# A change to a kernel

A Trainium2 kernel in raw Bass. Each change is traced through the code before it is run; then its result is given, and at the end why.

## The inputs

From the reference program:

~~~python
kernel_name = 'mk_prb_d1_jaxref_r8_047af4'
~~~

The reference program's inputs, by name, type and shape:

~~~text
L0_attn_x: float32 [2, 1024, 128]
L0_attn_qkv_w: float32 [384, 128]
L0_attn_qkv_b: float32 [384]
L0_attn_out_w: float32 [128, 128]
L0_attn_out_b: float32 [128]
L0_ffn_ew: float32 [6, 3]
L0_ffn_act_w: float32 [6]
L0_ffn_We: float32 [20, 128, 128]
L0_ffn_be: float32 [20, 128]
L0_ffn_Wq: float32 [6, 128, 128]
L0_ffn_Wk: float32 [6, 128, 128]
L0_ffn_Wv: float32 [6, 128, 128]
L0_ffn_Wo: float32 [6, 128, 128]
L0_ffn_ln_g: float32 [128]
L0_ffn_ln_b: float32 [128]
~~~

## The kernel

This version passes the check below. Parts that the changes do not touch are left out, as marked.

~~~python
import concourse.bass as bass
from concourse import mybir
from contextlib import ExitStack
F32 = mybir.dt.float32
BF16 = mybir.dt.bfloat16
ACT = mybir.ActivationFunctionType
ALU = mybir.AluOpType
AX = mybir.AxisListType
D = 128
NB, S = 2, 1024
T = NB * S
TT = T // 128
TB = S // 128
CH = 512
NCH = S // CH
HA, DA = 16, 8
HB, DB = 8, 16
NODES, PREV = 6, 5
UP = 8
RING = 4
STAGES = 4
KROW = 96
MROW = KROW
KALL = KROW + 3
GQ = 256
VW = 32
LROW = 16
SCALE_A, SCALE_B = DA ** -0.5, DB ** -0.5
EPS_A, EPS_B = 1e-5, 1e-6
MASKED = -1e30
Q_ROWS = [(0, 3, 1), (3, 6, 2), (4, 5, 1)]
K_ROWS = [(2, 5, 1), (1, 6, 4), (0, 1, 1)]
def edges():
    first, out = 0, []
    for c in range(NODES):
        n = min(c + 1, PREV)
        out.append(((first + n - 1, first, first + n // 2), (c, c - n + 1, c - n + 1 + n // 2)))
        first += n
    return out
KEY_TILES = {"A": [[0], [1, 7], [2, 6], [3, 5], [4]], "B": [[j] for j in range(TB)]}
N_TILES = {kind: len(KEY_TILES[kind]) for kind in "AB"}
N_PROBS = {"A": 5, "B": 4}
MT_SLOT = {"A": 1, "B": 3}
def key_tiles(kind, i):
    out, at = [], 0
    for j in KEY_TILES[kind][i]:
        q0 = 128 * j if kind == "A" else 0
        out.append((j, at, q0))
        at += S - q0
    return out
def query_tiles(kind, i):
    if kind == "B":
        return [(i, 0, S)]
    return [(TB - 1 - j, at, at + S - q0) for j, at, q0 in key_tiles(kind, i)]
def width(kind, i):
    return query_tiles(kind, i)[-1][2]
def pieces(kind, i):
    return [(lo, min(lo + CH, width(kind, i))) for lo in range(0, width(kind, i), CH)]
def last_tile(kind, g):
    return [j for tiles in KEY_TILES[kind] for j in tiles if kind == "B" or 128 * j < GQ * (g + 1)][-1]
N_PIECES = {k: sum(len(pieces(k, j)) for j in range(N_TILES[k])) for k in "AB"}
NODE_AT = {(4, 1): ("node", 0), (4, 5): ("node", 1)}
PREP_AT = {(4, 7): ("q", 0), (5, 1): ("q", 1), (5, 5): ("k", 0), (5, 7): ("k", 1),
           (6, 1): ("v", 0), (6, 5): ("v", 1)}
PREP_A_AT = {(2, 2): ("q", 0), (3, 2): ("q", 1), (4, 2): ("k", 0), (5, 2): ("k", 1),
             (6, 2): ("v", 0), (6, 4): ("v", 1)}
XA_AT = {(1, 1): ("xa", 0), (1, 5): ("xa", 1), (2, 1): ("xa", 2), (2, 5): ("xa", 3)}
FIN_AT = {(4, 1): ("fin", 0), (4, 5): ("fin", 1)}
START_AT = {(0, 0): ("bias", 1), (0, 1): ("bias", 2), (0, 2): ("bias", 3),
# ... lines 70 to 72 left out
KINDS = ["A0", "AL", "AZ", "B0", "BL", "BE", "T"]
TIMES = {"A0": 1, "AL": NB * HA // UP - 2, "AZ": 1, "B0": 1, "BL": (NODES - 1) * NB, "BE": 1, "T": 1}
EXTRA = {"A0": START_AT, "AL": {}, "AZ": PREP_A_AT, "B0": PREP_AT, "BL": {**NODE_AT, **PREP_AT},
         "BE": {**XA_AT, **FIN_AT}, "T": {}}
PREPARES = ("AZ", "B0", "BL")
CUT_AT = {**{k: {} for k in ("A0", "AL", "BE", "T")}, "AZ": {3: [0], 4: [1], 5: [2], 6: [3]},
          "B0": {5: [0, 1], 6: [2, 3]}, "BL": {5: [0, 1], 6: [2, 3]}}
READ_AT = {"B0": {2: [0], 3: [1]}, "BL": {2: [0]}, "BE": {2: [0]}, "T": {2: [0]}}
SPREAD_AT = {"B0": 4, "BL": 3, "BE": 3, "T": 2}
NORM_AT = {"B0": 7, "BL": 3, "BE": 3}
STEPS = {k: 3 if k == "T" else UP for k in KINDS}
TURNS = {k: N_TILES["A"] if k[0] == "A" else TB for k in KINDS}
def step_at(kind, which, turn):
    if which is None:
        return None
    turns = [0, 2, 3, 5, 6] if which == "A" and kind[0] != "A" else list(range(N_TILES[which]))
    return turns.index(turn) if turn in turns else None
def which_turns(kind):
    return "A" if kind[0] == "A" else "B"
def kind_at(kind, k, lag):
    if k - lag >= 0:
        return None if kind == "T" else kind[0]
    return {"A0": None, "AL": "A", "AZ": "A", "B0": "A", "BL": "B", "BE": "B", "T": "B"}[kind]
class Count:
    def __init__(self, **per):
        self.per = {k: per.get(k, 0) for k in KINDS}
    def before(self, kind, r):
        n = sum(self.per[x] * TIMES[x] for x in KINDS[:KINDS.index(kind)])
        return n + r * self.per[kind] if TIMES[kind] > 1 and self.per[kind] else n
    def after(self, kind, r):
        return self.before(kind, r) + self.per[kind]
def pieces_before(kind, k):
    return sum(N_PIECES[kind_at(kind, u, 2)] for u in range(k) if kind_at(kind, u, 2))
def steps_before(kind, k, lag):
    return sum(N_TILES[kind_at(kind, u, lag)] for u in range(k) if kind_at(kind, u, lag))
PHASES = Count(A0=1, AL=1, AZ=1, B0=1, BL=1, BE=1)
PIECES = Count(**{k: pieces_before(k, STEPS[k]) for k in KINDS})
MAXIMA = Count(**{k: steps_before(k, UP, 0) for k in KINDS if k != "T"})
ADDED = Count(**{k: steps_before(k, STEPS[k], 2) for k in KINDS})
PREPS = Count(AZ=1, B0=1, BL=1)
PREP_STEPS = Count(**{k: len(EXTRA[k]) for k in ("AZ", "B0", "BL")})
NODE_PHASES = Count(BL=1)
NORMS = Count(B0=NB, BL=1, BE=1, T=1)
CUR_COPIES = Count(BL=4)
CUR_FIRST = 2
FINISH = [(0, TB), (TB, TB // 2), (TB + TB // 2, TB // 2)]
N_CONST = 10 + 2 * RING
def added(kind, r, k):
    if k < -3:
        return ADDED.before(kind, r) - (N_TILES[kind_at(kind, 0, 3)] if kind_at(kind, 0, 3) else 0)
    return ADDED.before(kind, r) + steps_before(kind, k + 3, 2)
def piece_no(kind, k, j):
    which = kind_at(kind, k, 2)
    return pieces_before(kind, k) + sum(len(pieces(which, t)) for t in range(j))
def prep_no(kind, what, w):
    return [v for _, v in sorted(EXTRA[kind].items())].index((what, w)) + 1
def dual_attention_kernel(nc, x, w_qk, w_va, w_oa, b_a, out_b, cos, sin, ew, act_w, we_t, we_q,
                          be, wq, wk, wv, wo, ln_g, ln_b, out):
    ctx = ExitStack()
    with ctx:
        def sb(name, shape, dt=F32):
            return ctx.enter_context(nc.sbuf_tensor(name, shape, dt))
        def pb(name, shape, dt=F32):
            return ctx.enter_context(nc.psum_tensor(name, shape, dt))
        def sem(name):
            return ctx.enter_context(nc.semaphore(name))
        qk_dram = {"A": nc.dram_tensor("dram_qk_a", (2, 6, NB * HA * DA, S), BF16).ap(),
                   "B": nc.dram_tensor("dram_qk_b", (2, 6, NB * HB * DB, S), BF16).ap()}
        raw_dram = {"A": nc.dram_tensor("dram_raw_a", (NB * HA, 128, GQ), F32).ap(),
                    "B": nc.dram_tensor("dram_raw_b", (NB * HB, 128, GQ), F32).ap()}
        rec_dram = {"A": nc.dram_tensor("dram_rec_a", (NB, HA, S), F32).ap(),
                    "B": nc.dram_tensor("dram_rec_b", (NB, HB, S), F32).ap()}
        srcT = sb("srcT", [128, NODES * T])
        xtok = sb("xtok", [128, TT * D])
        qs = [sb(f"qs{s}", [128, S], BF16) for s in range(RING)]
        ks = [sb(f"ks{s}", [128, S], BF16) for s in range(RING)]
        vs = [sb(f"vs{s}", [128, TB, VW]) for s in range(RING)]
        probs = [sb(f"probs{s}", [128, S]) for s in range(N_PROBS["B"])]
        vtok_a = sb("vtok_a", [128, TT * D])
        vtok_b = sb("vtok_b", [128, NB * TB * D])
        comp = sb("comp", [128, NODES * 5 * D])
        cur = sb("cur", [128, 4 * D])
# ... lines 155 to 170 left out
        sums = sb("sums", [128, 4 * 64])
        rope = [sb(f"rope{s}", [128, CH]) for s in range(2)]
        ident = sb("ident", [128, 128])
        ident_h = sb("ident_h", [128, 128], BF16)
        mask_q = sb("mask_q", [128, 128], BF16)
        mask_k = sb("mask_k", [128, 128], BF16)
        ones_row = sb("ones_row", [1, 128])
        ewb = sb("ewb", [128, NODES * 3])
        actb = sb("actb", [128, NODES])
        be_sb = sb("be_sb", [128, NODES * 3])
        vbias = sb("vbias", [128, NODES * 3])
        row_o = sb("row_o", [1, 128])
        row_n = sb("row_n", [1, 128])
        lng = sb("lng", [128, D])
        lnb = sb("lnb", [128, D])
        stats = sb("stats", [128, TT * 6])
        mv = sb("mv", [128, TT * 2])
        rstd = sb("rstd", [128, TT])
        power = sb("power", [128, TT])
        zeros = sb("zeros", [128, CH])
        fin = sb("fin", [128, T])
        raw_w = srcT[:, 2 * T:5 * T]
        we_t_sb = raw_w[:, 0:NODES * 3 * D]
        we_q_sb = raw_w[:, NODES * 3 * D:NODES * 4 * D]
        w4_sb = raw_w[:, NODES * 4 * D:NODES * 8 * D]
        xn = fin
        exps = {"B": probs, "A": probs + [rec_b]}
        s1 = [pb(f"s1_{n}", [128, S]) for n in range(2)]
        s2 = [pb(f"s2_{n}", [128, CH]) for n in range(2)]
# ... lines 200 to 208 left out
         rope_full, rope_hi, rope_res, rope_mid, a_low, va_ps, va_sb, comp_ps, comp_sb, wo_ready, bias_ps,
         bias_used, x_ready, cur_ready, s1_ready, max_done,
         max_parts, mt_ready, mrow_sb, s2_ready, exp_done, pv_done, ctx_sb, vs_ready, prep_ps, prep_full,
         parts_done, v_ready, node_ready, vsrc_in, sums_in, ctx_in, rec_ready, rec_out, rec_in, ctx_ready, last_ctx, xa_ps,
         xa_done, fin_ps, fin_sb, fin_stats, fin_pow, out_ready, stored) = [sem(n) for n in sems.split()]
        x_in = [sem(f"x_in{n}") for n in range(NB)]
        qk_in = [sem(f"qk_in{n}") for n in range(RING)]
        mrow_in = [sem(f"mrow_in{n}") for n in range(RING)]
        ctx_out = [sem(f"ctx_out{n}") for n in range(2)]
        written = sem("written")
        a_written = [sem(f"a_written{n}") for n in range(STAGES)]
        half = [s1[n // 2][:, n % 2 * CH:(n % 2 + 1) * CH] for n in range(4)]
        misc_rows = misc[0:3 * TB, 0:64].bitcast(BF16)
        def need(eng, s, value):
            if isinstance(value, int) and value <= 0:
                return
            eng.wait_ge(s, value)
# ... lines 226 to 236 left out
        def head_row(kind, r, k, b):
            if kind[0] == "A" or kind == "B0" and k < 0:
                return {"A0": 0, "AL": r * UP + UP, "AZ": 3 * UP, "B0": 4 * UP}[kind] + k
            here = {"B0": 0, "BL": b * -1 + 1, "BE": 1, "T": 0}[kind]
            other = {"B0": 1, "BL": b, "BE": 0, "T": 1}[kind]
            return here * HB + k if 0 <= k < UP else other * HB + k % UP
        block = ctx.enter_context(nc.Block())
        @block.sync
        def _(sp):
            xt = x.rearrange("(t p) d -> p t d", p=128)
            def load_x(h):
                sp.dma_start(xtok[:, h * S:(h + 1) * S].rearrange("p (t d) -> p t d", d=D),
                             xt[:, h * TB:(h + 1) * TB, :]).then_inc(x_in[h], 16)
# ... lines 250 to 268 left out
            sp.dma_start(lnb[:, :], ln_b.partition_broadcast(128)).then_inc(wb_in, 16)
            def write_parts(which, n, rows, op, w, done, parts_ready, only=(0, 1, 2)):
                for part in only:
                    lo, hi, step = (Q_ROWS, K_ROWS)[op][part]
                    groups = len(range(lo, hi, step))
                    sp.wait_ge(*parts_ready[part])
                    sp.dma_start(qk_dram[which][op, lo:hi:step, rows, w * CH:(w + 1) * CH
                                                ].rearrange("r p s -> p r s"),
                                 parts[n % STAGES][:, part:part + 1, :].broadcast_to([128, groups, CH])
                                 ).then_inc(done, 16)
            def write_a(n, only=(0, 1, 2)):
                b, w, op = n // (2 * NCH), n // 2 % NCH, n % 2
                write_parts("A", n, slice(b * 128, (b + 1) * 128), op, w, a_written[n % STAGES],
                            [(rope_hi, n + 1), (rope_mid, n + 1), (a_low, n + 1)], only)
# ... lines 283 to 290 left out
            def load_unit(kind, r, k, b):
                which = "B" if kind[0] == "B" or (kind, k) == ("AZ", UP) else "A"
                row = 0 if (kind, k) == ("AZ", UP) else head_row(kind, r, k, b)
                dims, slot = (DA, DB)[which == "B"], k % RING
                if k < UP:
                    need(sp, pv_done, added(kind, r, k - RING))
                else:
                    need(sp, written, 4 * 3 * 16 * PREPS.after(kind, r))
                for op, dst in ((0, qs[slot]), (1, ks[slot])):
                    sp.dma_start(dst[0:6 * dims, :],
                                 qk_dram[which][op, :, bass.ds(row * dims, dims), :]
                                 ).then_inc(qk_in[slot], 16)
            sp.wait_ge(dve_const, 3 * RING)
            sp.wait_ge(pool_const, N_CONST)
            load_unit("A0", 0, 0, 0)
            def store(n):
                t0, tiles = FINISH[n]
                sp.wait_ge(out_ready, n + 1)
                sp.dma_start(out.rearrange("(t p) d -> p t d", p=128)[:, t0:t0 + tiles, :],
                             fin[:, t0 * D:(t0 + tiles) * D].rearrange("p (t d) -> p t d", d=D)).then_inc(stored, 16)
            def norm_batches(kind, b):
                return {"B0": [0, 1], "BL": [b], "BE": [0], "T": [1]}.get(kind, [])
            def read_before(kind, r, b, which_of, what):
                which, heads, width = ("A", HA, DA) if kind == "B0" else ("B", HB, DB)
                cols = heads * S // 128
                for n in which_of:
                    batch = norm_batches(kind, b)[n]
                    raw = raw_dram[which][bass.ds(batch * heads, heads), :, :]
                    if what == "sums":
                        sp.dma_start(sums[:, n * cols:(n + 1) * cols],
                                     raw[:, LROW:128:VW, :].rearrange("h g (a n) -> h g a n", n=cols)
                                     ).then_inc(sums_in, 16)
                        continue
                    dst = ctx_a[:, n * S:(n + 1) * S] if which == "A" else ctx_b
                    for g in range(S // GQ):
                        sp.dma_start(dst[:, g * GQ:(g + 1) * GQ], raw[:, g * VW:g * VW + width, :]
                                     ).then_inc(ctx_in, 16)
            def spread_reciprocals(kind, r, b):
                which, heads, width = ("A", HA, DA) if kind == "B0" else ("B", HB, DB)
                cols = heads * S // 128
                sp.wait_ge(rec_ready, NORMS.after(kind, r))
                for n, batch in enumerate(norm_batches(kind, b)):
                    sp.dma_start(rec_dram[which][bass.ds(batch, 1), :, :].rearrange("o h (a n) -> (o h a) n", n=cols),
                                 sums[:, n * cols:(n + 1) * cols]).then_inc(rec_out, 16)
                sp.wait_ge(rec_out, 16 * NORMS.after(kind, r))
                for n, batch in enumerate(norm_batches(kind, b)):
                    dst = table[:, n * S:(n + 1) * S] if which == "A" else rec_b[:, :]
                    src = rec_dram[which][bass.ds(batch, 1), :, :].rearrange("o h n -> (o h) n")
                    sp.dma_start(dst, src.unsqueeze(1).broadcast_to([heads, width, S])).then_inc(rec_in, 16)
            def phase(kind, r, c, b):
                ph = PHASES.before(kind, r)
                for k in range(STEPS[kind]):
                    u = UP * ph + k
                    if k < UP - 1 and kind != "T":
                        load_unit(kind, r, k + 1, b)
                    if kind_at(kind, k, 3):
                        sp.wait_ge(ctx_sb, u - 2)
                        sp.dma_start(raw_dram[kind_at(kind, k, 3)][bass.ds(head_row(kind, r, k - 3, b), 1), :, :
                                                                   ].rearrange("o p n -> (o p) n"),
                                     csb[(k - 3) % 2][:, :]).then_inc(ctx_out[(k - 3) % 2], 16)
                    if k in READ_AT.get(kind, {}):
                        for s in ctx_out if k == 2 else ():
                            sp.wait_ge(s, 16 * (UP // 2) * ph)
                        sp.wait_ge(prep_ps, PREP_STEPS.before(kind, r))
                        if kind == "T":
                            sp.wait_ge(fin_ps, 2)
                        read_before(kind, r, b, READ_AT[kind][k], "sums")
                    if k == SPREAD_AT.get(kind):
                        spread_reciprocals(kind, r, b)
                    if kind_at(kind, k, 1):
                        sp.wait_ge(mrow_sb, u)
                        sp.dma_start(qs[(k - 1) % RING][MROW:KALL, :].rearrange("a (i n) -> a i n", n=128),
                                     mrows[(k - 1) % 2][:, :]).then_inc(mrow_in[(k - 1) % RING], 16)
                    if k in READ_AT.get(kind, {}):
                        read_before(kind, r, b, READ_AT[kind][k], "contexts")
                    if kind == "A0" and 3 <= k < 3 + 2 * NCH:
                        write_a(2 * NCH + k - 3)
                    if kind == "A0" and k == UP - 1:
                        for s in a_written:
                            sp.wait_ge(s, 2 * 3 * 16)
                    if kind in PREPARES and k == 5:
                        need(sp, node_ready, 2 * NODE_PHASES.after(kind, r))
                        need(sp, prep_ps, PREP_STEPS.before(kind, r))
                        sp.dma_start(vsrc[:, :], srcT[:, bass.ds((c + 1) // 2 * T + b * S, S)]
                                     ).then_inc(vsrc_in, 16)
                    for n in CUT_AT[kind].get(k, []):
                        g = 4 * PREPS.before(kind, r) + n
                        write_parts("B", n, bass.ds(b * 128, 128), n // 2, n % 2, written,
                                    [(parts_done, 4 * g + 1), (parts_done, 4 * g + 3), (parts_done, 4 * g + 4)])
                    if k == UP - 1 and kind not in ("BE", "T"):
                        load_unit(kind, r, UP, b)
                    if kind == "T" and k == 1:
                        store(0)
            walk(sp, phase)
            for n in range(1, len(FINISH)):
                store(n)
            sp.wait_ge(stored, 16 * len(FINISH))
            for s in ctx_out:
                sp.wait_ge(s, 16 * UP // 2 * (NB * HA // UP + NODES * NB))
# ... lines 390 to 392 left out
        def _(pool):
            pl = nc.gpsimd
            pl.memset(ident[:, :], 0.0).then_inc(pool_const, 1)
            pl.memset(mask_q[:, :], 0.0).then_inc(pool_const, 1)
            pl.memset(mask_k[:, :], 0.0).then_inc(pool_const, 1)
            pool.wait_ge(pool_const, 3)
            pl.affine_select(out=ident[:, :], in_=ident[:, :], pattern=[[-1, 128]], compare_op=ALU.not_equal,
                             fill=1.0, base=0, channel_multiplier=1).then_inc(pool_const, 1)
            pl.memset(power[:, :], -0.5).then_inc(pool_const, 1)
            pool.wait_ge(pool_const, 5)
            pl.tensor_copy(ident_h[:, :], ident[:, :]).then_inc(pool_const, 1)
            for n in range(NB):
                pool.wait_ge(ln_stats, n + 1)
                pl.tensor_tensor(rstd[:, n * TB:(n + 1) * TB], rstd[:, n * TB:(n + 1) * TB],
                                 power[:, n * TB:(n + 1) * TB], ALU.pow).then_inc(ln_pow, 1)
            pl.affine_select(out=mask_q[:, :], in_=mask_q[:, :], pattern=[[-1, 128]], compare_op=ALU.is_ge,
                             fill=MASKED, base=0, channel_multiplier=1).then_inc(pool_const, 1)
            pl.affine_select(out=mask_k[:, :], in_=mask_k[:, :], pattern=[[1, 128]], compare_op=ALU.is_ge,
                             fill=MASKED, base=0, channel_multiplier=-1).then_inc(pool_const, 1)
            pl.memset(ones_row[:, :], 1.0).then_inc(pool_const, 1)
            pl.memset(zeros[:, :], 0.0).then_inc(pool_const, 1)
            pool.wait_ge(dve_const, 3 * RING)
            for s in range(RING):
                pl.memset(vs[s][:, :, LROW:LROW + 1], 1.0).then_inc(pool_const, 1)
            for s in range(RING):
                pool.wait_ge(pool_const, N_CONST - RING + s)
                pl.memset(ks[s][MROW:128, :], 1.0).then_inc(pool_const, 1)
            pool.wait_ge(pool_const, N_CONST)
            def low_part(n):
                pool.wait_ge(rope_mid, n + 1)
                pl.tensor_tensor(parts[n % STAGES][:, 2, :], full[n % STAGES][:, :], parts[n % STAGES][:, 1, :],
                                 ALU.subtract).then_inc(a_low, 1)
            def deviations(n):
                t0, tiles = FINISH[n]
                pool.wait_ge(fin_stats, n + 1)
                pl.tensor_tensor(rstd[:, t0:t0 + tiles], rstd[:, t0:t0 + tiles], power[:, t0:t0 + tiles], ALU.pow
                                 ).then_inc(fin_pow, 1)
            def rest(n):
                pool.wait_ge(rope_hi, n + 1)
                pl.tensor_tensor(full[n % STAGES][:, :], full[n % STAGES][:, :], parts[n % STAGES][:, 0, :],
                                 ALU.subtract).then_inc(rope_res, 1)
# ... lines 434 to 439 left out
            def phase(kind, r, c, b):
                ph = PHASES.before(kind, r)
                for k in range(STEPS[kind]):
                    u = UP * ph + k
                    if kind_at(kind, k, 1):
                        v, nm, mp = u - 1, neg_max[(k - 1) % 2], mparts[(k - 1) % 2]
                        pool.wait_ge(max_done, MAXIMA.before(kind, r) + (steps_before(kind, k, 0) if k else 0))
                        need(pool, mt_ready, v - 1)
                        pl.tensor_tensor(mp[:, 0:TB], nm[:, :], zeros[:, 0:TB], ALU.add).then_inc(max_parts, 1)
                        pool.wait_ge(max_parts, 4 * v + 1)
                        pl.tensor_tensor(mres[:, :], nm[:, :], mp[:, 0:TB], ALU.subtract).then_inc(max_parts, 1)
                        pool.wait_ge(max_parts, 4 * v + 2)
                        pl.tensor_tensor(mp[:, TB:2 * TB], mres[:, :], zeros[:, 0:TB], ALU.add).then_inc(max_parts, 1)
                        pool.wait_ge(max_parts, 4 * v + 3)
# ... lines 454 to 517 left out
        def _(act):
            def transposed(g):
                act.wait_ge(xt_ps, g + 1)
                nc.scalar.copy(srcT[:, g * CH:(g + 1) * CH], half[g]).then_inc(xt_sb, 1)
            def high_part(n):
                act.wait_ge(rope_full, n + 1)
                need(act, a_written[n % STAGES], 3 * 16 * (n // STAGES))
                nc.scalar.copy(parts[n % STAGES][:, 0, :], full[n % STAGES][:, :]).then_inc(rope_hi, 1)
            def middle_part(n):
                act.wait_ge(rope_res, n + 1)
                nc.scalar.copy(parts[n % STAGES][:, 1, :], full[n % STAGES][:, :]).then_inc(rope_mid, 1)
            def values_a(g):
                act.wait_ge(va_ps, g + 1)
                nc.scalar.copy(vtok_a[:, g * CH:(g + 1) * CH], half[2 + g]).then_inc(va_sb, 1)
            def products(n):
                for w in range(3):
                    act.wait_ge(comp_ps, n + 1)
                    nc.scalar.activation(comp[:, (5 * n + w) * D:(5 * n + w + 1) * D],
                                         half[n % 4][:, w * D:(w + 1) * D], ACT.Copy,
                                         scale=ewb[:, 3 * n + w:3 * n + w + 1]).then_inc(comp_sb, 1)
# ... lines 538 to 552 left out
            def phase(kind, r, c, b):
                ph = PHASES.before(kind, r)
                for k in range(STEPS[kind]):
                    u = UP * ph + k
                    for i in range(TURNS[kind]):
                        if i == MT_SLOT[which_turns(kind)] + 1 and kind_at(kind, k, 1):
                            act.wait_ge(mt_ready, u)
                            need(act, mrow_in[(k - 3) % RING], 16 * (2 * ph + (k - 3) // RING + 1)
                                 if kind_at(kind, k, 3) else 0)
                            nc.scalar.copy(mrows[(k - 1) % 2][:, :], misc_rows).then_inc(mrow_sb, 1)
                        which = kind_at(kind, k, 2)
                        j = step_at(kind, which, i)
                        if j is not None:
                            x0 = PIECES.before(kind, r) + piece_no(kind, k, j)
                            scale = (SCALE_A, SCALE_B)[which == "B"]
                            buf = exps[which][j % N_PROBS[which]]
                            need(act, pv_done, added(kind, r, k - 3) + j - N_PROBS[which] + 1)
                            for n, (lo, hi) in enumerate(pieces(which, j)):
                                bank = (piece_no(kind, k, j) + n) % 2
                                act.wait_ge(s2_ready, x0 + n + 1)
                                nc.scalar.activation(buf[:, lo:hi], s2[bank][:, 0:hi - lo], ACT.Exp,
                                                     scale=scale).then_inc(exp_done, 1)
                        if i == 0 and kind_at(kind, k, 3):
                            act.wait_ge(pv_done, added(kind, r, k - 3))
                            need(act, ctx_out[(k - 3) % 2], 16 * ((UP // 2) * ph + (k - 3) // 2))
                            nc.scalar.copy(csb[(k - 3) % 2][:, :], cps[:, 0:GQ]).then_inc(ctx_sb, 1)
                        if kind == "A0" and 2 <= k < 2 + 2 * NCH and i == 1:
                            high_part(2 * NCH + k - 2)
                        if kind == "A0" and 2 <= k < 2 + 2 * NCH and i == 3:
                            middle_part(2 * NCH + k - 2)
                        done = (k, i - 1) if i else (k - 1, TURNS[kind] - 1)
                        if done in EXTRA[kind]:
                            extra(kind, r, c, b, ph, *EXTRA[kind][done])
            def extra(kind, r, c, b, ph, what, w):
# ... lines 587 to 601 left out
                elif what == "v":
                    act.wait_ge(prep_ps, steps)
                    need(act, vs_ready, UP * ph)
                    nc.scalar.copy(vtok_b[:, bass.ds(b * TB * D + w * CH, CH)], misc[:, :]).then_inc(v_ready, 1)
                elif what == "va":
                    act.wait_ge(va_ps, w + 1)
                    nc.scalar.copy(vtok_a[:, w * CH:(w + 1) * CH], misc[:, :]).then_inc(va_sb, 1)
                elif what == "fin":
                    act.wait_ge(fin_ps, w + 1)
                    nc.scalar.copy(fin[:, w * CH:(w + 1) * CH], misc[:, :]).then_inc(fin_sb, 1)
            walk(act, phase)
            for w in range(NCH):
                act.wait_ge(fin_ps, NCH + w + 1)
                nc.scalar.copy(fin[:, S + w * CH:S + (w + 1) * CH], (misc, s2[0])[w][:, :]).then_inc(fin_sb, 1)
        @block.vector
        def _(dve):
            ve = nc.vector
            order = [0]
            def after(ins):
                order[0] += 1
                ins.then_inc(dve_order, 1)
                dve.wait_ge(dve_order, order[0])
            def moments(src, t0, tiles):
                for t in range(t0, t0 + tiles):
                    last = ve.bn_stats(stats[:, 6 * t:6 * t + 6], src[:, t * D:(t + 1) * D])
                after(last)
                for t in range(t0, t0 + tiles):
                    last = ve.bn_aggr(mv[:, 2 * t:2 * t + 2], stats[:, 6 * t:6 * t + 6])
                after(last)
            for s in range(RING):
                for ring in (qs[s][:, :], ks[s][:, :], vs[s][:, :, :]):
                    ve.memset(ring, 0.0).then_inc(dve_const, 1)
            for n in range(NB):
                dve.wait_ge(x_in[n], 16)
                moments(xtok, n * TB, TB)
                ve.tensor_scalar_add(rstd[:, n * TB:(n + 1) * TB], mv[:, 2 * n * TB + 1:2 * (n + 1) * TB:2], EPS_A
                                     ).then_inc(ln_stats, 1)
            for t in range(TT):
                if t % TB == 0:
                    dve.wait_ge(ln_pow, t // TB + 1)
                ve.tensor_scalar(xn[:, t * D:(t + 1) * D], xtok[:, t * D:(t + 1) * D], mv[:, 2 * t:2 * t + 1],
                                 rstd[:, t:t + 1], ALU.subtract, ALU.mult).then_inc(xn_ready, 1)
            def turn(m, bank):
                n, h = m // 2, m % 2
                w, op = n // 2 % NCH, n % 2
# ... lines 647 to 688 left out
            def last_moments(n):
                t0, tiles = FINISH[n]
                dve.wait_ge(fin_sb, (t0 + tiles) // 4)
                moments(fin, t0, tiles)
                ve.tensor_scalar_add(rstd[:, t0:t0 + tiles], mv[:, 2 * t0 + 1:2 * (t0 + tiles):2], EPS_B
                                     ).then_inc(fin_stats, 1)
# ... lines 695 to 705 left out
            def phase(kind, r, c, b):
                ph = PHASES.before(kind, r)
                if kind == "T":
                    last_moments(0)
                    finish(0)
                for k in range(STEPS[kind]):
                    u = UP * ph + k
                    for i in range(TURNS[kind]):
                        if kind != "T":
                            if i == 0:
                                need(dve, max_parts, 4 * (u - 1))
                            n = steps_before(kind, k, 0) + i
                            dve.wait_ge(s1_ready, MAXIMA.before(kind, r) + n + 1)
                            for t, lo, hi in query_tiles(kind[0], i):
                                last = ve.tensor_reduce(neg_max[k % 2][:, t:t + 1], s1[n % 2][:, lo:hi], AX.X,
                                                        ALU.max, negate=True)
                            last.then_inc(max_done, 1)
                        if NORMS.per[kind] and (k, i) == ((2, 7) if kind == "T" else (SPREAD_AT[kind], 1)):
                            dve.wait_ge(sums_in, 16 * NORMS.after(kind, r))
                            cols = (HA if kind == "B0" else HB) * S // 128
                            for n in range(NORMS.per[kind]):
                                ve.reciprocal(sums[:, n * cols:(n + 1) * cols], sums[:, n * cols:(n + 1) * cols]
                                              ).then_inc(rec_ready, 1)
                        what, g = EXTRA[kind].get((k, i), ("", 0))
                        if what == "bias":
                            biases(g)
                        if what == "rot":
                            turn(g, misc)
                        if what == "xa":
                            dve.wait_ge(x_ready, 1)
                            dve.wait_ge(xa_ps, g + 1)
                            ve.tensor_tensor(xtok[:, g * CH:(g + 1) * CH], misc[:, :], xtok[:, g * CH:(g + 1) * CH],
                                             ALU.add).then_inc(xa_done, 1)
# ... lines 739 to 749 left out
        def _(pe):
            te = nc.tensor
            def mm(dst, lhsT, rhs, start=True, stop=True):
                return te.matmul(dst, lhsT, rhs, start=start, stop=stop)
            pe.wait_ge(pool_const, 4)
            def transposes(batch):
                for t in range(batch * TB, (batch + 1) * TB):
                    pe.wait_ge(xn_ready, t + 1)
                    last = te.transpose(half[t // 4][:, t % 4 * 128:(t % 4 + 1) * 128], xn[:, t * D:(t + 1) * D],
                                        ident[:, :])
                    if t % 4 == 3:
                        last.then_inc(xt_ps, 1)
            def rotate(m, bank):
                chunk, w = m // 4, m % 4
                mm(bank[:, :], w_a[:, w * D:(w + 1) * D], srcT[:, chunk * CH:(chunk + 1) * CH]).then_inc(rot_ps, 1)
            def values_a(g, bank):
                for t in range(4):
                    last = mm(bank[:, t * D:(t + 1) * D], srcT[:, (4 * g + t) * D:(4 * g + t + 1) * D],
                              w_a[:, 4 * D:5 * D])
                last.then_inc(va_ps, 1)
            def products(n):
                need(pe, va_sb, min(n - 1, 2))
                need(pe, comp_sb, 3 * (n - 3))
                for w in range(3):
                    last = mm(half[n % 4][:, w * D:(w + 1) * D], we_t_sb[:, (3 * n + w) * D:(3 * n + w + 1) * D],
                              w4_sb[:, (w * NODES + n) * D:(w * NODES + n + 1) * D])
                last.then_inc(comp_ps, 1)
# ... lines 777 to 818 left out
            def context(which, u, i, k, exp_no):
                pe.wait_ge(exp_done, exp_no)
                if i == 0:
                    need(pe, ctx_sb, u)
                    pe.wait_ge(vs_ready, u + 1)
                for j, at, q0 in key_tiles(which, i):
                    for g in range(q0 // GQ, S // GQ):
                        lo, hi = max(g * GQ, q0), (g + 1) * GQ
                        last = te.matmul(cps[g * VW:(g + 1) * VW, lo - g * GQ:GQ], vs[k % RING][:, j, :],
                                         exps[which][i % N_PROBS[which]][:, at + lo - q0:at + hi - q0],
                                         start=(i == 0), stop=(j == last_tile(which, g)),
                                         tile_position=(0, g * VW))
                last.then_inc(pv_done, 1)
# ... lines 832 to 844 left out
            def bank_free(kind, r, k, i, extra):
                uses = [(u, MT_SLOT[which_turns(kind)], 0, "mt", u) for u in range(STEPS[kind]) if kind_at(kind, u, 1)]
                uses = sorted(uses + [(*at, 1, *v) for at, v in EXTRA[kind].items()])
                n = [x[:3] for x in uses].index((k, i, int(extra)))
                if n:
                    need(pe, *release(kind, r, *uses[n - 1][3:]))
                else:
                    need(pe, mrow_sb, UP * PHASES.before(kind, r) - 1)
            def extra(kind, r, c, b, what, w):
# ... lines 854 to 886 left out
                else:
                    pe.wait_ge(ctx_ready, NORMS.after(kind, r))
                    last_node(0, w, misc, ("skip", "context"))
            def last_node(batch, w, bank, terms):
                at = (5 * (NODES - 1)) * D
                for t in range(4 * w, 4 * w + 4):
# ... lines 893 to 897 left out
                        mm(dst, ones_row[:, :], row_n[:, :], start=False, stop=False)
                    if "context" in terms:
                        last = mm(dst, ctx_b[:, tok], comp[:, at + 3 * D:at + 4 * D], start=False,
                                  stop="skip" in terms or t % 4 == 3)
                if "context" in terms:
                    last.then_inc(fin_ps, 1)
            def phase(kind, r, c, b):
                ph = PHASES.before(kind, r)
                for k in range(STEPS[kind]):
                    u = UP * ph + k
                    which = kind_at(kind, k, 2)
                    for i in range(TURNS[kind]):
                        j = step_at(kind, which, i)
                        if j is not None:
                            q, ky = qs[(k - 2) % RING], ks[(k - 2) % RING]
                            if i == 0:
                                pe.wait_ge(mrow_in[(k - 2) % RING], 16 * (2 * ph + (k - 2) // RING + 1))
                            for n, (lo, hi) in enumerate(pieces(which, j)):
                                x0 = piece_no(kind, k, j) + n
                                bank = s2[x0 % 2]
                                need(pe, exp_done, PIECES.before(kind, r) + x0 - 1)
                                for t, at, q0 in key_tiles(which, j):
                                    first, end = max(lo, at), min(hi, at + S - q0)
                                    if first >= end:
                                        continue
                                    diagonal = which == "A" and first == at
                                    last = mm(bank[:, first - lo:end - lo], ky[0:KALL, t * 128:(t + 1) * 128],
                                              q[0:KALL, q0 + first - at:q0 + end - at], stop=not diagonal)
                                    if diagonal:
                                        last = mm(bank[:, at - lo:at - lo + 128], ident_h[:, :], mask_k[:, :],
                                                  start=False)
                                last.then_inc(s2_ready, 1)
                        if kind != "T":
                            q, ky = qs[k % RING], ks[k % RING]
                            if i == 0:
                                pe.wait_ge(qk_in[k % RING], 32 * (2 * ph + k // RING + 1))
                            n = steps_before(kind, k, 0) + i
                            need(pe, max_done, MAXIMA.before(kind, r) + n - 1)
                            for t, at, end in query_tiles(kind[0], i):
                                for lo, hi in pieces(kind[0], i):
                                    lo, hi = max(lo, at), min(hi, end)
                                    if lo >= hi:
                                        continue
                                    diagonal = kind[0] == "A" and hi == end
                                    last = mm(s1[n % 2][:, lo:hi], q[0:KROW, t * 128:(t + 1) * 128],
                                              ky[0:KROW, lo - at:hi - at], stop=not diagonal)
                                    if diagonal:
                                        last = mm(s1[n % 2][:, end - 128:end], ident_h[:, :], mask_q[:, :],
                                                  start=False)
                            last.then_inc(s1_ready, 1)
                        if i == 0 and kind_at(kind, k, 3):
                            context(kind_at(kind, k, 3), u - 3, N_TILES[kind_at(kind, k, 3)] - 1, k - 3,
                                    PIECES.before(kind, r) + pieces_before(kind, k))
                        elif j:
                            context(which, u - 2, j - 1, k - 2, PIECES.before(kind, r) + piece_no(kind, k, j))
                        if i == MT_SLOT[which_turns(kind)] and kind_at(kind, k, 1):
                            pe.wait_ge(max_parts, 4 * u)
                            bank_free(kind, r, k, i, False)
                            te.transpose(misc_rows, mparts[(k - 1) % 2][:, :], ident_h[:, :]).then_inc(mt_ready, 1)
                        if (k, i) in EXTRA[kind]:
                            bank_free(kind, r, k, i, True)
                            extra(kind, r, c, b, *EXTRA[kind][k, i])
# ... lines 960 to 966 left out
def rotation_tables():
    import numpy as np
    half = DA // 2
    inv = (1.0 / np.float32(10000.0) ** (np.arange(half, dtype=np.float32) / np.float32(half))).astype(np.float32)
    angles = np.outer(np.arange(S, dtype=np.float32), inv).astype(np.float32)
    cos, sin = np.cos(angles).T, np.sin(angles).T
    cos = np.tile(np.concatenate([cos, cos]), (HA, 1))
    sin = np.tile(np.concatenate([-sin, sin]), (HA, 1))
    return np.ascontiguousarray(cos, dtype=np.float32), np.ascontiguousarray(sin, dtype=np.float32)
def kernel(**inputs):
# ... lines 977 to 1002 left out
    args = [nc.dram_tensor(f"in_{k}", v.shape, mybir.dt.from_np(v.dtype), kind="ExternalInput").ap()
            for k, v in arrays.items()]
    out = nc.dram_tensor("out", (T, D), F32, kind="ExternalOutput").ap()
# ... lines 1006 to 1009 left out
~~~

## The check

Each version is built for the chip and then run in the instruction-level simulator with its race detector on. The run must end, and the outputs must be finite and agree with the reference within bounds. A version can fail by a data race, a semaphore race, a deadlock, NaN or inf, wrong values, a read of memory that it has not written, or a refusal by the build. The simulator fills memory that was never written with NaN and refuses most reads of bytes that still belong to an earlier tile. The race detector takes semaphore waits and drains, with what follows from them, as order. Queue order serves between TensorE's matmuls and transposes, except in the row-tile case below; on another engine it does not order a compute instruction's write after an earlier compute instruction's read, whatever the distance. It also counts as data races, when nothing orders them, two engines on one PSUM bank and 32-partition quadrant, reads included; two matmuls from different row tiles of one tiling mode into one bank and quadrant; and two Pool instructions in which different Q7 cores both read or both write the same 16 partitions, the cores being counted from each operand's start partition. A wait on an engine's compute instruction covers its earlier compute instructions. Most reads of SBUF or PSUM bytes last written under another tensor's name are refused, padding included.

## Change 1, to the kernel above

~~~diff
--- before.py
+++ after.py
@@ -19,9 +19,12 @@
 UP = 8
 RING = 4
 STAGES = 4
-KROW = 96
-MROW = KROW
-KALL = KROW + 3
+TERMS = 6
+HALF = 64
+K_ROW = {"A": TERMS * 8, "B": TERMS * 16}
+FIRST = {"A": HALF, "B": 0}
+MROW = {w: FIRST[w] + K_ROW[w] for w in "AB"}
+KALL = {w: MROW[w] + 3 for w in "AB"}
 GQ = 256
 VW = 32
 LROW = 16
@@ -109,6 +112,7 @@
 PIECES = Count(**{k: pieces_before(k, STEPS[k]) for k in KINDS})
 MAXIMA = Count(**{k: steps_before(k, UP, 0) for k in KINDS if k != "T"})
 ADDED = Count(**{k: steps_before(k, STEPS[k], 2) for k in KINDS})
+PHASES_OF = {"A": Count(A0=1, AL=1, AZ=1), "B": Count(B0=1, BL=1, BE=1)}
 PREPS = Count(AZ=1, B0=1, BL=1)
 PREP_STEPS = Count(**{k: len(EXTRA[k]) for k in ("AZ", "B0", "BL")})
 NODE_PHASES = Count(BL=1)
@@ -116,7 +120,7 @@
 CUR_COPIES = Count(BL=4)
 CUR_FIRST = 2
 FINISH = [(0, TB), (TB, TB // 2), (TB + TB // 2, TB // 2)]
-N_CONST = 10 + 2 * RING
+N_CONST = 17 + 3 * RING
 def added(kind, r, k):
     if k < -3:
         return ADDED.before(kind, r) - (N_TILES[kind_at(kind, 0, 3)] if kind_at(kind, 0, 3) else 0)
@@ -144,8 +148,8 @@
                     "B": nc.dram_tensor("dram_rec_b", (NB, HB, S), F32).ap()}
         srcT = sb("srcT", [128, NODES * T])
         xtok = sb("xtok", [128, TT * D])
-        qs = [sb(f"qs{s}", [128, S], BF16) for s in range(RING)]
-        ks = [sb(f"ks{s}", [128, S], BF16) for s in range(RING)]
+        qs = {w: [sb(f"qs_{w}{s}", [128, S], BF16) for s in range(RING)] for w in "AB"}
+        ks = {w: [sb(f"ks_{w}{s}", [128, S], BF16) for s in range(RING)] for w in "AB"}
         vs = [sb(f"vs{s}", [128, TB, VW]) for s in range(RING)]
         probs = [sb(f"probs{s}", [128, S]) for s in range(N_PROBS["B"])]
         vtok_a = sb("vtok_a", [128, TT * D])
@@ -174,6 +178,9 @@
         ident_h = sb("ident_h", [128, 128], BF16)
         mask_q = sb("mask_q", [128, 128], BF16)
         mask_k = sb("mask_k", [128, 128], BF16)
+        swap_h = sb("swap_h", [128, 128], BF16)
+        swap_q = sb("swap_q", [128, 128], BF16)
+        swap_k = sb("swap_k", [128, 128], BF16)
         ones_row = sb("ones_row", [1, 128])
         ewb = sb("ewb", [128, NODES * 3])
         actb = sb("actb", [128, NODES])
@@ -188,7 +195,7 @@
         rstd = sb("rstd", [128, TT])
         power = sb("power", [128, TT])
         zeros = sb("zeros", [128, CH])
-        fin = sb("fin", [128, T])
+        fin = vtok_a
         raw_w = srcT[:, 2 * T:5 * T]
         we_t_sb = raw_w[:, 0:NODES * 3 * D]
         we_q_sb = raw_w[:, NODES * 3 * D:NODES * 4 * D]
@@ -212,7 +219,7 @@
          parts_done, v_ready, node_ready, vsrc_in, sums_in, ctx_in, rec_ready, rec_out, rec_in, ctx_ready, last_ctx, xa_ps,
          xa_done, fin_ps, fin_sb, fin_stats, fin_pow, out_ready, stored) = [sem(n) for n in sems.split()]
         x_in = [sem(f"x_in{n}") for n in range(NB)]
-        qk_in = [sem(f"qk_in{n}") for n in range(RING)]
+        qk_in = {w: [sem(f"qk_in_{w}{n}") for n in range(RING)] for w in "AB"}
         mrow_in = [sem(f"mrow_in{n}") for n in range(RING)]
         ctx_out = [sem(f"ctx_out{n}") for n in range(2)]
         written = sem("written")
@@ -296,11 +303,11 @@
                     need(sp, pv_done, added(kind, r, k - RING))
                 else:
                     need(sp, written, 4 * 3 * 16 * PREPS.after(kind, r))
-                for op, dst in ((0, qs[slot]), (1, ks[slot])):
-                    sp.dma_start(dst[0:6 * dims, :],
-                                 qk_dram[which][op, :, bass.ds(row * dims, dims), :]
-                                 ).then_inc(qk_in[slot], 16)
-            sp.wait_ge(dve_const, 3 * RING)
+                for first in ((0, HALF) if which == "A" else (0,)):
+                    for op, dst in ((0, qs[which][slot]), (1, ks[which][slot])):
+                        sp.dma_start(dst[first:first + TERMS * dims, :],
+                                     qk_dram[which][op, :, bass.ds(row * dims, dims), :]
+                                     ).then_inc(qk_in[which][slot], 16)
             sp.wait_ge(pool_const, N_CONST)
             load_unit("A0", 0, 0, 0)
             def store(n):
@@ -359,7 +366,8 @@
                         spread_reciprocals(kind, r, b)
                     if kind_at(kind, k, 1):
                         sp.wait_ge(mrow_sb, u)
-                        sp.dma_start(qs[(k - 1) % RING][MROW:KALL, :].rearrange("a (i n) -> a i n", n=128),
+                        ahead = kind_at(kind, k, 1)
+                        sp.dma_start(qs[ahead][(k - 1) % RING][MROW[ahead]:KALL[ahead], :].rearrange("a (i n) -> a i n", n=128),
                                      mrows[(k - 1) % 2][:, :]).then_inc(mrow_in[(k - 1) % RING], 16)
                     if k in READ_AT.get(kind, {}):
                         read_before(kind, r, b, READ_AT[kind][k], "contexts")
@@ -411,12 +419,24 @@
                              fill=MASKED, base=0, channel_multiplier=-1).then_inc(pool_const, 1)
             pl.memset(ones_row[:, :], 1.0).then_inc(pool_const, 1)
             pl.memset(zeros[:, :], 0.0).then_inc(pool_const, 1)
-            pool.wait_ge(dve_const, 3 * RING)
+            for swapped in (swap_h, swap_q, swap_k):
+                pl.memset(swapped[:, :], 0.0).then_inc(pool_const, 1)
+            for w in "AB":
+                for s in range(RING):
+                    pl.memset(ks[w][s][96:128, :], 1.0).then_inc(pool_const, 1)
+            pool.wait_ge(pool_const, 13)
+            pl.affine_select(out=swap_h[:, :], in_=swap_h[:, :], pattern=[[-1, 128]], compare_op=ALU.not_equal,
+                             fill=1.0, base=HALF, channel_multiplier=1).then_inc(pool_const, 1)
+            pl.affine_select(out=swap_q[:, :], in_=swap_q[:, :], pattern=[[-1, 128]], compare_op=ALU.is_ge,
+                             fill=MASKED, base=HALF, channel_multiplier=1).then_inc(pool_const, 1)
+            pl.affine_select(out=swap_k[:, :], in_=swap_k[:, :], pattern=[[1, 128]], compare_op=ALU.is_ge,
+                             fill=MASKED, base=HALF, channel_multiplier=-1).then_inc(pool_const, 1)
+            pool.wait_ge(pool_const, 14 + 2 * RING)
+            pl.affine_select(out=swap_h[:, :], in_=swap_h[:, :], pattern=[[-1, 128]], compare_op=ALU.not_equal,
+                             fill=1.0, base=-HALF, channel_multiplier=1).then_inc(pool_const, 1)
+            pool.wait_ge(dve_const, RING)
             for s in range(RING):
                 pl.memset(vs[s][:, :, LROW:LROW + 1], 1.0).then_inc(pool_const, 1)
-            for s in range(RING):
-                pool.wait_ge(pool_const, N_CONST - RING + s)
-                pl.memset(ks[s][MROW:128, :], 1.0).then_inc(pool_const, 1)
             pool.wait_ge(pool_const, N_CONST)
             def low_part(n):
                 pool.wait_ge(rope_mid, n + 1)
@@ -629,8 +649,7 @@
                     last = ve.bn_aggr(mv[:, 2 * t:2 * t + 2], stats[:, 6 * t:6 * t + 6])
                 after(last)
             for s in range(RING):
-                for ring in (qs[s][:, :], ks[s][:, :], vs[s][:, :, :]):
-                    ve.memset(ring, 0.0).then_inc(dve_const, 1)
+                ve.memset(vs[s][:, :, :], 0.0).then_inc(dve_const, 1)
             for n in range(NB):
                 dve.wait_ge(x_in[n], 16)
                 moments(xtok, n * TB, TB)
@@ -901,6 +920,33 @@
                                   stop="skip" in terms or t % 4 == 3)
                 if "context" in terms:
                     last.then_inc(fin_ps, 1)
+            def query_pieces(kind, i):
+                cut = [(t, at, end, max(lo, at), min(hi, end))
+                       for t, at, end in query_tiles(kind[0], i) for lo, hi in pieces(kind[0], i)]
+                return [x for x in cut if x[3] < x[4]]
+            def scores_by_query(kind, k, bank, t, at, end, lo, hi):
+                q, ky, rows = qs[kind[0]][k % RING], ks[kind[0]][k % RING], K_ROW[kind[0]]
+                diagonal = kind[0] == "A" and hi == end
+                last = mm(bank[:, lo:hi], q[0:rows, t * 128:(t + 1) * 128], ky[0:rows, lo - at:hi - at],
+                          stop=not diagonal)
+                if diagonal:
+                    mm(bank[:, end - 128:end], ident_h[0:HALF, :], mask_q[0:HALF, :], start=False, stop=False)
+                    last = mm(bank[:, end - 128:end], swap_h[0:HALF, :], swap_q[0:HALF, :], start=False)
+                return last
+            def scores_by_key(which, k, j, bank, lo, hi):
+                q, ky, rows = qs[which][k % RING], ks[which][k % RING], slice(FIRST[which], KALL[which])
+                for t, at, q0 in key_tiles(which, j):
+                    first, end = max(lo, at), min(hi, at + S - q0)
+                    if first >= end:
+                        continue
+                    diagonal = which == "A" and first == at
+                    last = mm(bank[:, first - lo:end - lo], ky[rows, t * 128:(t + 1) * 128],
+                              q[rows, q0 + first - at:q0 + end - at], stop=not diagonal)
+                    if diagonal:
+                        to = bank[:, at - lo:at - lo + 128]
+                        mm(to, ident_h[HALF:128, :], mask_k[HALF:128, :], start=False, stop=False)
+                        last = mm(to, swap_h[HALF:128, :], swap_k[HALF:128, :], start=False)
+                return last
             def phase(kind, r, c, b):
                 ph = PHASES.before(kind, r)
                 for k in range(STEPS[kind]):
@@ -908,43 +954,25 @@
                     which = kind_at(kind, k, 2)
                     for i in range(TURNS[kind]):
                         j = step_at(kind, which, i)
-                        if j is not None:
-                            q, ky = qs[(k - 2) % RING], ks[(k - 2) % RING]
-                            if i == 0:
-                                pe.wait_ge(mrow_in[(k - 2) % RING], 16 * (2 * ph + (k - 2) // RING + 1))
-                            for n, (lo, hi) in enumerate(pieces(which, j)):
+                        by_key = pieces(which, j) if j is not None else []
+                        by_query = query_pieces(kind, i) if kind != "T" else []
+                        for n in range(max(len(by_key), len(by_query))):
+                            if n < len(by_key):
+                                if (j, n) == (0, 0):
+                                    pe.wait_ge(mrow_in[(k - 2) % RING], 16 * (2 * ph + (k - 2) // RING + 1))
                                 x0 = piece_no(kind, k, j) + n
-                                bank = s2[x0 % 2]
                                 need(pe, exp_done, PIECES.before(kind, r) + x0 - 1)
-                                for t, at, q0 in key_tiles(which, j):
-                                    first, end = max(lo, at), min(hi, at + S - q0)
-                                    if first >= end:
-                                        continue
-                                    diagonal = which == "A" and first == at
-                                    last = mm(bank[:, first - lo:end - lo], ky[0:KALL, t * 128:(t + 1) * 128],
-                                              q[0:KALL, q0 + first - at:q0 + end - at], stop=not diagonal)
-                                    if diagonal:
-                                        last = mm(bank[:, at - lo:at - lo + 128], ident_h[:, :], mask_k[:, :],
-                                                  start=False)
-                                last.then_inc(s2_ready, 1)
-                        if kind != "T":
-                            q, ky = qs[k % RING], ks[k % RING]
-                            if i == 0:
-                                pe.wait_ge(qk_in[k % RING], 32 * (2 * ph + k // RING + 1))
-                            n = steps_before(kind, k, 0) + i
-                            need(pe, max_done, MAXIMA.before(kind, r) + n - 1)
-                            for t, at, end in query_tiles(kind[0], i):
-                                for lo, hi in pieces(kind[0], i):
-                                    lo, hi = max(lo, at), min(hi, end)
-                                    if lo >= hi:
-                                        continue
-                                    diagonal = kind[0] == "A" and hi == end
-                                    last = mm(s1[n % 2][:, lo:hi], q[0:KROW, t * 128:(t + 1) * 128],
-                                              ky[0:KROW, lo - at:hi - at], stop=not diagonal)
-                                    if diagonal:
-                                        last = mm(s1[n % 2][:, end - 128:end], ident_h[:, :], mask_q[:, :],
-                                                  start=False)
-                            last.then_inc(s1_ready, 1)
+                                scores_by_key(which, k - 2, j, s2[x0 % 2], *by_key[n]).then_inc(s2_ready, 1)
+                            if n < len(by_query):
+                                if (i, n) == (0, 0):
+                                    pe.wait_ge(qk_in[kind[0]][k % RING], (64 if kind[0] == "A" else 32)
+                                               * (2 * PHASES_OF[kind[0]].before(kind, r) + k // RING + 1))
+                                tile = steps_before(kind, k, 0) + i
+                                if n == 0:
+                                    need(pe, max_done, MAXIMA.before(kind, r) + tile - 1)
+                                last = scores_by_query(kind, k, s1[tile % 2], *by_query[n])
+                                if n == len(by_query) - 1:
+                                    last.then_inc(s1_ready, 1)
                         if i == 0 and kind_at(kind, k, 3):
                             context(kind_at(kind, k, 3), u - 3, N_TILES[kind_at(kind, k, 3)] - 1, k - 3,
                                     PIECES.before(kind, r) + pieces_before(kind, k))
~~~

### Trace

1. The diff, hunk by hunk.
- Constants: `K_ROW` A=48, B=96; `FIRST` A=64, B=0; `MROW` A=112, B=96; `KALL` A=115, B=99.
- `PHASES_OF` counts A and B phases separately.
- `N_CONST` goes from 18 to 29.
- `qs`, `ks` become separate rings for A and B.
- New bf16 tiles `swap_h`, `swap_q`, `swap_k`.
- `fin = vtok_a`, so `xn` aliases `vtok_a` too.
- `qk_in` splits per kind.
- `load_unit`: A loads rows 0:48 and 64:112; the sync wait on `dve_const` goes.
- The maxima DMA targets `qs[ahead]` rows `MROW:KALL`.
- Pool: swap tiles built, `ks` rows 96:128 set to 1, waits changed.
- DVE zeroes only `vs`.
- PE: `scores_by_query` (s1, rows 0:48, masks rows 0:64) and `scores_by_key` (s2, rows 64:115, masks rows 64:128).
- PE `phase` interleaves key and query pieces; new `qk_in` thresholds.

2. `pool_const` count. The first ten increments are unchanged, with `zeros` as the tenth. Swap memsets are 11 to 13, `ks` memsets 14 to 21, the three selects 22 to 24, the second `swap_h` select 25, `vs` memsets 26 to 29. The total equals 17 + 12 = 29. `pool.wait_ge(pool_const, 13)` covers the swap memsets; `14 + 2 * RING` = 22 is the first `swap_h` select, which the second reads. `dve_const` now reaches 4 and `pool.wait_ge(dve_const, RING)` asks for 4. The counts agree.

3. Unwritten rows after the zeroing is removed. A by query reads rows 0:48, written by the `first = 0` load. A by key reads 64:115: rows 64:112 from the `first = HALF` load, `qs` rows 112:115 from the maxima DMA behind `mrow_in`, `ks` rows 112:115 from the memset of 96:128. B reads 0:96 from the load and 96:99 from the same two sources. The A load overwrites `ks` rows 96:112, ordered after the memset by `sp.wait_ge(pool_const, N_CONST)`. Rows 48:64 are never read. Every row read has a writer.

4. `qk_in` thresholds. An A load issues four DMAs, 64; a B load two, 32. A0, k=0: 64·(0+0+1) = 64. A0, k=4, slot 0: 128. AL r=0, k=0: `PHASES_OF["A"].before` = 1, so 64·3 = 192; slot 0 has had A0 k=0, k=4 and the k=8 load, 192. AL r=1, k=5: 64·(4+1+1) = 384, six loads on slot 1. The k=8 load of AZ picks `which = "B"`, so B0 k=0 waits 32 and gets 32. BE k=7: before = 11, 32·24, slot 3 has two loads in each of 12 phases. No threshold is short or unreachable.

5. `(j, n) == (0, 0)` against `i == 0`. `step_at` uses turns `[0, 2, 3, 5, 6]` or `range`, so j = 0 falls at i = 0 in both. The maxima DMA at B0 k=0 has `ahead` = "A", slot 3, and `scores_by_key` at B0 k=1 reads `qs["A"][-1 % 4]` = slot 3. The slots match.

6. Mask values. With the convention that builds `ident` (fill where base + p − j fails the compare), `swap_h` has ones at j = p+64 and j = p−64. By query: `ident_h[0:64]` gives output rows 0:64 from `mask_q`; `swap_h[0:64]` gives output row p+64 from `swap_q[p]`, kept where 64+p−j ≥ 0, which is `mask_q[p+64]`. By key: `swap_h[64:128]` gives output row m = p−64 from `swap_k[p]`, kept where 64−p+n ≥ 0, i.e. n ≥ m, which is `mask_k[m]`. The masks reproduce the old ones.

7. Row tiles on PSUM. Within s1, every A matmul starts at partition 0 with at most 64 rows. Within s2, every A matmul starts at 64. The two row tiles write different tensors, and the Trainium skill's page "PSUM — Partial Sum Buffer" forbids only different row tiles on one bank at once. B matmuls use 96 or 99 rows, another tiling mode, and bank reuse passes through `exp_done` and `max_done`. `rows` 64:115 starts at a legal tile position. No shared bank shows here.

8. Interleaved waits. A0 k=2, i=1: `by_key` = two pieces, `by_query` = (t=6, 0:512), (t=6, 512:896), (t=0, 896:1024). PE waits `exp_done` for x0−1 between query pieces; ACT's exp needs `s2_ready` and `pv_done` from contexts of earlier turns, as before. `s1_ready` still rises once per turn. No cycle forms.

9. The alias `xn = fin = vtok_a`. Does ACT's `values_a(g)` overwrite `xn` before PE has read it? The writer is `nc.scalar.copy(vtok_a[:, g * CH:(g + 1) * CH], half[2 + g])` after `va_ps` ≥ g+1, for g = 0, 1, so columns 0:1024, tiles 0 to 7. The readers of those columns are `transposes(0)`. PE `values_a` reads `srcT` chunk g, which ACT writes after `xt_ps`, so `va_ps` comes from a PE instruction later than those transposes, and a wait on it covers the earlier ones. DVE's writes of `xn` raise `xn_ready`, and PE's transposes wait for it. Batch 1: the `"va"` extra writes from `misc` after `va_ps` ≥ w+1, in A0, after `transposes(1)`; `half[2+g]` use also puts it after them. The call order is in left-out lines; the data flow through `srcT` forces it.

10. The late use of the alias. ACT writes `fin[:, w * CH:...]` in BE after `fin_ps`. The last readers of `vtok_a` fill `vs` for A units and increment `vs_ready`; that code is left out. PE waits `vs_ready` ≥ u+1 in `context` for every later unit, and `fin_ps` comes from PE eleven phases on, so the chain orders the write. The name is the same tensor, so no foreign-name read arises. In T, `fin` accesses are unchanged.

11. Ring reuse. The load waits `pv_done` at `added(kind, r, k - RING)`, unchanged; separate rings only lengthen reuse distance. The k=8 load waits only `written`, but it follows `sp.wait_ge(ctx_sb, u - 2)` at k=7, i.e. unit 4's context, the last user of slot 0. In A0 and AL this holds with the new rows 64:112 too.

12. Pool neighbours. The `ks` memsets write different tensors, starting at partition 96; the old code separated them by waits because they followed... the relevant rule is different cores on the same 16 partitions, counted from the operand's start. A memset at start 96 has cores 0 and 1 writing partitions 96:128. The preceding swap memsets start at 0, so cores 6 and 7 write partitions 96:128. The old code's `pool.wait_ge(pool_const, N_CONST - RING + s)` put a wait before the first `ks` memset, after the full-height `vs` memsets. Now `pl.memset(swap_k[:, :], 0.0)` (13) is followed by `pl.memset(ks["A"][0][96:128, :], 1.0)` (14) with no wait between; `wait_ge(pool_const, 13)` comes after the loop. It also does not cover 14 to 21 against the selects 22 to 24. The check counts two such Pool writes as a data race.

13. Space. The rings add 16 KiB and the swaps 768 B, `fin` frees 8 KiB; the total cannot be formed from the printed lines.

14. Weighing. Counts, masks and aliasing close. Step 12 is certain on every schedule and arises in the setup: core 0 and core 6 both write partitions 96:112 in unordered Pool instructions. An SBUF refusal would come earlier but is unshown. The forecast is a data race.

Verdict before the run: it fails with a data race (chance of passing: 13 in 100).

### Result

The version failed with a data race.

~~~text
RaceCondition: Serialization hazard (Pool instruction with Q7 core 6 writing SBUF partitions 96-111 then Pool instruction with Q7 core 0 writing SBUF partitions 96-111): the earlier instruction is Pool instruction #20 and engine Pool is only synchronized with Pool instructions through #10 when the current instruction issues; two Q7 cores both reading, or both writing, the same 16 SBUF partitions at the same time can corrupt data and hang the Pool engine (seen on trn2 hardware). Make the Pool engine wait for the earlier instruction's completion before it issues the current one.
Earlier instruction:
I-1206 :  PL Memset out=[dt.bfloat16@swap_k_set:[[128, 128], [1, 128]]] mode=Const constant=0  update:S[pool_const]++1
Current instruction:
I-1207 :  PL Memset out=[dt.bfloat16@ks_A0_set+98304:[[1024, 32], [1, 1024]]] mode=Const constant=16256  update:S[pool_const]++1
~~~

## Trying a fix

Step 12 found it. The message's core 6 is `swap_k`'s memset, increment 13, starting at partition 0; core 0 is `ks_A0`'s, increment 14, starting at 96. The loop's other side has the same slip: selects 22 to 24 follow memsets 14 to 21 behind a count of 13.

~~~diff
--- before.py
+++ after.py
@@ -422,8 +422,9 @@
             for swapped in (swap_h, swap_q, swap_k):
                 pl.memset(swapped[:, :], 0.0).then_inc(pool_const, 1)
+            pool.wait_ge(pool_const, 13)
             for w in "AB":
                 for s in range(RING):
                     pl.memset(ks[w][s][96:128, :], 1.0).then_inc(pool_const, 1)
-            pool.wait_ge(pool_const, 13)
+            pool.wait_ge(pool_const, 13 + 2 * RING)
             pl.affine_select(out=swap_h[:, :], in_=swap_h[:, :], pattern=[[-1, 128]], compare_op=ALU.not_equal,
                              fill=1.0, base=HALF, channel_multiplier=1).then_inc(pool_const, 1)
~~~

The wait for 13 now stands before the first `ks` memset and covers every full-height Pool write ahead of it. The wait for 21 puts all eight `ks` memsets before select 22. Both counts come from instructions issued earlier on Pool, so neither can hang, and the total stays 29. The `ks` memsets use the same cores among themselves. The remaining risk is a later fault that this early stop hid, in the row tiles, the alias of `vtok_a` or a left-out wait. Chance of passing: 80 in 100.

The patched version passed the check.

The run confirms that the two waits together clear the reported pair and that no further fault shows in the simulator; the patched version was not run on a chip. Both are completion waits, so the patch cures the fault. It gives up the overlap of the `ks` memsets with the swap memsets before them and the selects after them. Neither wait was tested alone, so the need for the second rests on the check's rule. The printed Pool lines show no other place to mend.

## Why change 1 failed

The deciding rule comes from the check and the message: two unordered Pool instructions may not both write the same 16 partitions from different Q7 cores, counted from each operand's start partition. The tensors may differ; the rule goes by partitions.

Before the change, `pool.wait_ge(pool_const, N_CONST - RING + s)`, 14 at s = 0, protected the `ks` memsets from the full-height `vs` memsets ahead of them. The message says that such an overlap can corrupt data and hang the Pool engine, as seen on trn2 hardware.

The trace in hindsight. The forecast of the trace was right, and step 12 decided it. Steps 9 and 10 rested on left-out lines for the order of accesses to `vtok_a`, and step 7 assumed the tiling modes of the 48-, 51- and 64-row matmuls. The patched version differs from the failing one only in Pool waits, so those doubts and the SBUF total of step 13 are settled for the build and the simulator only.

To carry over. When Pool instructions are added or moved, or the waits around them are removed, compare the start partitions of the operands of every two that no wait separates, not only of neighbours. Where both write, or both read, the same 16 partitions from different Q7 cores, a completion wait or an explicit drain must stand between the two, even when the tensors differ. A write starting at partition 96 that has full-height writes both before and after it therefore needs a wait or an explicit drain on each side; with such a write on one side only, one wait or drain is enough.
